# A change to a kernel

A Trainium2 kernel in Tile for eight cores. Each change is traced through the code before it is run; then its result is given, and at the end why.

## The inputs

From the reference program:

~~~python
kernel_name = 'mk_recurrent_d1_jaxref_r8_5aaa19'
_drawn_inputs = setup_float32
def setup_float32(seed: int=0):
    np.random.seed(seed)
    _w = jnp.asarray
    def _L0_attn_setup():
        import jax, jax.numpy as jnp
        import numpy as np
        KEY_DIM = 128
        SCALE = KEY_DIM ** (-0.5)
        key = jax.random.key(0)
        k1, k2, k3, k4 = jax.random.split(key, 4)
        B, S, E = (4, 256, 128)
        x = jax.random.normal(k1, (B, S, E), dtype=jnp.float32)
        WQ = jax.random.normal(k2, (KEY_DIM, E), dtype=jnp.float32) * E ** (-0.5)
        WK = jax.random.normal(k3, (KEY_DIM, E), dtype=jnp.float32) * E ** (-0.5)
        WV = jax.random.normal(k4, (KEY_DIM, E), dtype=jnp.float32) * E ** (-0.5)
        return {'x': x, 'WQ': WQ, 'WK': WK, 'WV': WV}
    _L0_attn_in = _L0_attn_setup()
    def _L0_ffn_setup():
        import jax, jax.numpy as jnp
        import numpy as np
        EPS = 1e-06
        N_EXPERTS = 8
        def _rms_norm(x, scale, eps=EPS):
            mean_sq = jnp.mean(x.astype(jnp.float32) ** 2, axis=-1, keepdims=True)
            s = scale.astype(jnp.float32) * jax.lax.rsqrt(mean_sq + eps)
            return x * s.astype(x.dtype)
        def _dist2(x, y):
            nx = jnp.sum(x ** 2, axis=-1)[..., :, None]
            ny = jnp.sum(y ** 2, axis=-1)[..., None, :]
            return nx + ny - 2.0 * (x @ y.T)
        key = jax.random.key(0)
        ks = jax.random.split(key, 5)
        dim, hidden, E = (128, 256, N_EXPERTS)
        x = jax.random.normal(ks[0], (4, 256, dim), dtype=jnp.float32)
        scale = jnp.ones((dim,), dtype=jnp.float32)
        centroids = jax.random.normal(ks[1], (E, dim), dtype=jnp.float32)
        up_w = jax.random.normal(ks[2], (E, dim, hidden * 2), dtype=jnp.float32) * dim ** (-0.5)
        down_w = jax.random.normal(ks[3], (E, hidden, dim), dtype=jnp.float32) * hidden ** (-0.5)
        return {'x': x, 'scale': scale, 'centroids': centroids, 'up_w': up_w, 'down_w': down_w}
    _L0_ffn_in = _L0_ffn_setup()
    _d = {'L0_attn_x': _L0_attn_in['x'], 'L0_attn_WQ': _L0_attn_in['WQ'], 'L0_attn_WK': _L0_attn_in['WK'], 'L0_attn_WV': _L0_attn_in['WV'], 'L0_ffn_scale': _L0_ffn_in['scale'], 'L0_ffn_centroids': _L0_ffn_in['centroids'], 'L0_ffn_up_w': _L0_ffn_in['up_w'], 'L0_ffn_down_w': _L0_ffn_in['down_w']}
    _x0 = _d['L0_attn_x']
    _d['L0_attn_x'] = jax.random.normal(jax.random.fold_in(jax.random.key(0), 1), (4, 512, 128), dtype=_x0.dtype)
    del _x0
    return _d
def setup_float32(seed=0):
    import zlib
    import numpy as np
    out = dict(_drawn_inputs(seed))
    spreads = {'L0_ffn_scale': (1.0, 0.2)}
    factors = {}
    for name, (base, spread) in spreads.items():
        noise = np.random.default_rng([zlib.crc32(name.encode()), seed]).standard_normal(out[name].shape)
        drawn = base * np.exp(spread * noise) if base else spread * noise
        out[name] = jnp.asarray(drawn.astype(out[name].dtype))
    for name, factor in factors.items():
        out[name] = (out[name] * factor).astype(out[name].dtype)
    return out
def setup_inputs():
    return {k: jnp.asarray(v).astype(jnp.bfloat16) for k, v in setup_float32(0).items()}
~~~

## The kernel

This version passes the check below.

~~~python
from contextlib import ExitStack
import concourse.bass as bass
import concourse.tile as tile
from concourse import mybir
from concourse.libnrt import PhysicalAddress
from concourse.replica_groups import get_dma_mask_from_physical
BF = mybir.dt.bfloat16
F32 = mybir.dt.float32
ALU = mybir.AluOpType
ACT = mybir.ActivationFunctionType
AX = mybir.AxisListType
NEG = -1.0e30
SCALE = 128.0 ** -0.5
def input_shard_spec():
    return {"L0_attn_x": (("core_a", "core_b"), None, None)}
def kernel(tc, ins, outs):
    nc = tc.nc
    x, out = ins["L0_attn_x"], outs[0]
    wq, wk, wv = ins["L0_attn_WQ"], ins["L0_attn_WK"], ins["L0_attn_WV"]
    scale, cent = ins["L0_ffn_scale"], ins["L0_ffn_centroids"]
    up, down = ins["L0_ffn_up_w"], ins["L0_ffn_down_w"]
    mm = nc.tensor.matmul
    dve, act, gp, pe = nc.vector, nc.scalar, nc.gpsimd, nc.tensor
    with ExitStack() as es:
        pool = es.enter_context(tc.sbuf_pool(name="sb", bufs=1))
        ps = es.enter_context(tc.psum_pool(name="ps", bufs=1))
        def sb(shape, dt, name):
            return pool.tile(shape, dt, name=name)
        def bank(tag, name, dt=F32):
            return ps.tile([128, 512 if dt == F32 else 1024], dt, name=name, tag=tag)
        def fl(ap):
            return ap.rearrange("p a b -> p (a b)")
        every = [sb([128, 8, 128], BF, f"every{i}") for i in range(2)]
        res = [sb([128, 128], BF, f"res{i}") for i in range(2)]
        with tc.manual_schedule():
            x_sb = sb([128, 4, 128], BF, "x_sb")
            cent_sb = sb([8, 128], BF, "cent_sb")
            sc_d = sb([128, 1], BF, "sc_d")
            wqk = sb([128, 2, 128], BF, "wqk")
            wv_sb = sb([128, 128], BF, "wv_sb")
            up_sb = sb([128, 8, 512], BF, "up_sb")
            dn_sb = sb([128, 8, 2, 128], BF, "dn_sb")
            nc.sync.dma_start(out=x_sb[:], in_=x.rearrange("b (p j) e -> p (b j) e", p=128))
            act.preload_act_table_set("natural_log_exp_and_others")
            act.dma_start(out=sc_d[:], in_=scale.rearrange("(d o) -> d o", o=1))
            nc.sync.dma_start(out=cent_sb[:], in_=cent[:, :])
            act.dma_start(out=wqk[:, 0, :], in_=wq[:, :])
            nc.sync.dma_start(out=wqk[:, 1, :], in_=wk[:, :])
            nc.sync.dma_start(out=up_sb[:, 0:4], in_=up[0:4].rearrange("e d h -> d e h"))
            nc.sync.dma_start(out=wv_sb[:], in_=wv[:, :])
            nc.sync.dma_start(out=up_sb[:, 4:8], in_=up[4:8].rearrange("e d h -> d e h"))
            nc.sync.dma_start(out=dn_sb[:], in_=down.rearrange("e (p k) d -> p e k d", k=2))
            one = sb([128, 128], BF, "one")
            dve.memset(one[:], 1.0)
            zero = sb([128, 128], BF, "zero")
            dve.memset(zero[:], 0.0)
            cneg = sb([128, 128], F32, "cneg")
            dve.memset(cneg[:], -1.0 / 128)
            hneg = sb([128, 128], F32, "hneg")
            dve.memset(hneg[:], -0.5)
            eps = sb([128, 2], F32, "eps")
            dve.memset(eps[:, 0:1], 1e-5)
            dve.memset(eps[:, 1:2], 1e-11)
            V = sb([128, 4, 129], BF, "V")
            dve.memset(V[:, :, 128:129], 1.0)
            vpar = dve.partition_id() % 2
            ident = sb([128, 128], BF, "ident")
            gp.affine_select(out=ident[:], in_=one[:], pattern=[[1, 128]], compare_op=ALU.is_equal, fill=0.0, base=0, channel_multiplier=-1)
            mS = sb([128, 3, 128], BF, "mS")
            mT = sb([128, 3, 128], BF, "mT")
            for k, op in ((0, ALU.is_gt), (1, ALU.is_ge)):
                gp.affine_select(out=mS[:, k], in_=zero[:], pattern=[[-1, 128]], compare_op=op, fill=NEG, base=0, channel_multiplier=1)
            cmat = sb([128, 128], F32, "cmat")
            gp.affine_select(out=cmat[:], in_=cneg[:], pattern=[[1, 128]], compare_op=ALU.not_equal, fill=1.0 - 1.0 / 128, base=0, channel_multiplier=-1)
            for k, op in ((0, ALU.is_gt), (1, ALU.is_ge)):
                gp.affine_select(out=mT[:, k], in_=zero[:], pattern=[[1, 128]], compare_op=op, fill=NEG, base=0, channel_multiplier=-1)
            scf = sb([128, 1], F32, "scf")
            gp.tensor_copy(scf[:], sc_d[:])
            own = lambda i: bass.ds(vpar + 2 * i, 1)
            xv = x_sb[:].rearrange("p (i q) d -> p i q d", q=2)
            warm_t = bank("P2", "warm")
            def warm(n, w=512):
                for _ in range(n):
                    mm(warm_t[:, 0:w].rearrange("p (a b) -> p a b", b=128), lhsT=one[:], rhs=one[:].rearrange("p (a b) -> p a b", a=1).broadcast_to([128, w // 128, 128]), start=True, stop=True)
            warm(4)
            S = [bank(f"S{i}", f"S{i}") for i in range(2)]
            def prefill(dst, pair, kinds):
                for n, kd in enumerate(kinds):
                    mm(dst[:, 128 * n:128 * n + 128], lhsT=ident[:], rhs=pair[:, kd, :], start=(n == 0), stop=False, skip_group_check=True)
            xl = sb([128, 4, 128], BF, "xl")
            st = sb([128, 4, 6], F32, "st")
            mv = sb([128, 4, 2], F32, "mv")
            dve.tensor_copy(mS[:, 2], mS[:, bass.ds(vpar, 1), :])
            dve.bn_stats(out=st[:, 0], in_=x_sb[:, own(0), :])
            dve.bn_stats(out=st[:, 1], in_=x_sb[:, own(1), :])
            dve.bn_aggr(out=mv[:, 0], in_=st[:, 0])
            dve.tensor_copy(xl[:, 0:2].rearrange("p i (q d) -> p i q d", q=1), xv[:, :, bass.ds(vpar, 1), :])
            dve.bn_aggr(out=mv[:, 1], in_=st[:, 1])
            prefill(S[0], mS, (1, 0, 2, 0))
            p_c = bank("P0", "p_c", BF)
            pe.transpose(p_c[:, 0:8], cent_sb[:], ident[0:8, 0:8])
            p_x = bank("P1", "p_x", BF)
            for i in range(2):
                pe.transpose(p_x[:, 128 * i:128 * i + 128], xl[:, i], ident[:])
            c2 = sb([128, 8], F32, "c2")
            dve.tensor_tensor(c2[:], p_c[:, 0:8], sc_d[:].broadcast_to([128, 8]), ALU.mult)
            dve.tensor_copy(xl[:, 2:4].rearrange("p i (q d) -> p i q d", q=1), xv[:, :, bass.ds(vpar * -1 + 1, 1), :])
            lnv = sb([128, 2, 4], F32, "lnv")
            rs = sb([128, 2, 4], F32, "rs")
            act.activation(lnv[:, 1, 0:2], mv[:, 0:2, 1], ACT.Ln, bias=eps[:, 1:2], scale=1.0 + 1e-6)
            act.activation(lnv[:, 0, 0:2], mv[:, 0:2, 1], ACT.Ln, bias=eps[:, 0:1])
            act.activation(rs[:, :, 0:2], lnv[:, :, 0:2], ACT.Exp, scale=-0.5)
            xoT = sb([128, 256], BF, "xoT")
            act.copy(xoT[:], p_x[:, 0:256])
            sq = sb([128, 8], F32, "sq")
            act.activation(sq[:], p_c[:, 0:8], ACT.Square)
            dve.bn_stats(out=st[:, 2], in_=xl[:, 2])
            p_m = bank("P2", "p_m")
            mm(p_m[:, 0:8], lhsT=cmat[:], rhs=c2[:], start=True, stop=True)
            p_a = bank("P4", "p_a")
            mm(p_a[:, 0:128], lhsT=wqk[:, 0], rhs=wqk[:, 1], start=True, stop=True)
            p_n = bank("P3", "p_n")
            mm(p_n[:, 0:8], lhsT=hneg[:], rhs=sq[:], start=True, stop=True)
            cT = sb([128, 2, 8], BF, "cT")
            dve.bn_stats(out=st[:, 3], in_=xl[:, 3])
            dve.tensor_copy(cT[:, 0], p_m[:, 0:8])
            for i in range(2, 4):
                dve.bn_aggr(out=mv[:, i], in_=st[:, i])
            dve.tensor_tensor(cT[:, 1], p_m[:, 0:8], cT[:, 0], ALU.subtract)
            cnb = sb([128, 8], F32, "cnb")
            act.copy(cnb[:], p_n[:, 0:8])
            act.activation(lnv[:, 0, 2:4], mv[:, 2:4, 1], ACT.Ln, bias=eps[:, 0:1])
            act.activation(rs[:, 0, 2:4], lnv[:, 0, 2:4], ACT.Exp, scale=-0.5)
            A = sb([128, 128], BF, "A")
            act.copy(A[:], p_a[:, 0:128])
            xn = sb([128, 4, 128], BF, "xn")
            def norm(j):
                dve.tensor_scalar(xn[:, j], xl[:, j], mv[:, j, 0:1], rs[:, 0, j:j + 1], ALU.subtract, ALU.mult)
            xr = sb([128, 2, 128], BF, "xr")
            for i in range(2):
                gp.tensor_scalar(xr[:, i], xl[:, i], mv[:, i, 0:1], rs[:, 1, i:i + 1], ALU.subtract, ALU.mult)
            p_l = bank("P5", "p_l")
            prefill(S[1], mS, (1, 1, 1, 2))
            for i in range(2):
                for k in range(2):
                    mm(p_l[:, 8 * i:8 * i + 8], lhsT=xoT[:, 128 * i:128 * i + 128], rhs=cT[:, k], start=(k == 0), stop=(k == 1))
            lg = sb([128, 2, 8], F32, "lg")
            lmax = sb([128, 2], F32, "lmax")
            oh = sb([128, 2, 8], BF, "oh")
            norm(0)
            for i in range(2):
                dve.scalar_tensor_tensor(lg[:, i], p_l[:, 8 * i:8 * i + 8], rs[:, 1, i:i + 1], cnb[:], ALU.mult, ALU.add)
            norm(1)
            dve.tensor_reduce(lmax[:], lg[:], AX.X, ALU.max)
            norm(2)
            for i in range(2):
                dve.tensor_scalar(oh[:, i], lg[:, i], lmax[:, i:i + 1], None, ALU.is_ge)
            norm(3)
            dve.tensor_copy(mT[:, 2], mT[:, bass.ds(vpar, 1), :])
            xnT = sb([128, 4, 128], BF, "xnT")
            xrT = sb([128, 2, 128], BF, "xrT")
            wvT = sb([128, 128], BF, "wvT")
            M = sb([128, 2, 8, 128], BF, "M")
            xre = sb([128, 2, 8, 128], BF, "xre")
            zT = sb([128, 256], BF, "zT")
            def mask_mm(pm, c0, i, e0, n):
                for k in range(n):
                    mm(pm[:, c0 + 128 * k:c0 + 128 * k + 128], lhsT=oh[:, i, e0 + k:e0 + k + 1].broadcast_to([128, 128]), rhs=ident[:], start=True, stop=True)
            def mask_copy(pm, c0, i, e0, n):
                act.copy(fl(M[:, i, e0:e0 + n]), pm[:, c0:c0 + 128 * n])
            def masked_in(i, e0, n):
                s_ = slice(e0, e0 + n)
                dve.tensor_tensor(xre[:, i, s_], xrT[:, i:i + 1].broadcast_to([128, n, 128]), M[:, i, s_], ALU.mult)
            p_w = bank("P1", "p_w", BF)
            pe.transpose(p_w[:, 0:128], wv_sb[:], ident[:])
            p_xn = bank("P0", "p_xn", BF)
            for j in range(2):
                pe.transpose(p_xn[:, 128 * j:128 * j + 128], xn[:, j], ident[:])
            p_r0 = bank("P2", "p_r0", BF)
            pe.transpose(p_r0[:, 0:128], xr[:, 0], ident[:])
            act.copy(fl(xnT[:, 0:2]), p_xn[:, 0:256])
            act.activation(xrT[:, 0], p_r0[:, 0:128], ACT.Copy, scale=scf[:])
            act.copy(wvT[:], p_w[:, 0:128])
            pma = bank("P3", "pma")
            pmb = bank("P4", "pmb")
            mask_mm(pma, 0, 0, 0, 2)
            mask_mm(pmb, 0, 0, 2, 2)
            p_z = bank("P5", "p_z")
            mm(p_z[:, 0:256], lhsT=A[:], rhs=fl(xnT[:, 0:2]), start=True, stop=True)
            mask_copy(pma, 0, 0, 0, 2)
            mask_copy(pmb, 0, 0, 2, 2)
            act.copy(zT[:], p_z[:, 0:256])
            masked_in(0, 0, 2)
            masked_in(0, 2, 2)
            p_xt = bank("P1", "p_xt", BF)
            for j in range(2, 4):
                pe.transpose(p_xt[:, 128 * j:128 * j + 128], xn[:, j], ident[:])
            act.copy(fl(xnT[:, 2:4]), p_xt[:, 256:512])
            pm = bank("P3", "pm1")
            mask_mm(pm, 0, 0, 4, 4)
            mask_copy(pm, 0, 0, 4, 4)
            masked_in(0, 4, 4)
            p_r1 = bank("P2", "p_r1", BF)
            pe.transpose(p_r1[:, 0:128], xr[:, 1], ident[:])
            act.activation(xrT[:, 1], p_r1[:, 0:128], ACT.Copy, scale=scf[:])
            ph = [None, None]
            def up_proj(i, h):
                for e in range(4 * h, 4 * h + 4):
                    for c in (2, 3, 0, 1):
                        v, k = divmod(c, 2)
                        mm(ph[i][:, 128 * c:128 * c + 128], lhsT=up_sb[:, e, 256 * v + k:256 * v + 256:2], rhs=xre[:, i, e], start=(e == 0 and c == 2), stop=(e == 7), skip_group_check=True)
            ph[0] = bank("P0", "h0")
            up_proj(0, 0)
            for i in range(2):
                mm(S[i][:], lhsT=zT[:, 128 * i:128 * i + 128], rhs=fl(xnT[:]), start=False, stop=True, skip_group_check=True)
            nmb = sb([128, 2], BF, "nmb")
            for i in range(2):
                dve.tensor_reduce(nmb[:, i:i + 1], S[i][:], AX.X, ALU.max, negate=True)
            for h, tag in ((0, "P4"), (1, "P1")):
                pm = bank(tag, f"pm{2 + h}")
                mask_mm(pm, 0, 1, 4 * h, 4)
                mask_copy(pm, 0, 1, 4 * h, 4)
                masked_in(1, 4 * h, 4)
            pT = sb([128, 4, 256], BF, "pT")
            T = [bank(("P2", "P3")[h], f"T{h}") for h in range(2)]
            for h in range(2):
                prefill(T[h], mT, ((1, 1, 0, 1), (2, 1, 0, 2))[h])
                for k in range(2):
                    mm(T[h][:, 256 * k:256 * k + 256], lhsT=xnT[:, 2 * h + k], rhs=zT[:], start=False, stop=False, skip_group_check=True)
            for h in range(2):
                for k in range(2):
                    for i in range(2):
                        c = 256 * k + 128 * i
                        mm(T[h][:, c:c + 128], lhsT=nmb[:, i:i + 1].broadcast_to([128, 128]), rhs=ident[:], start=False, stop=True, skip_group_check=True)
                act.activation(fl(pT[:, 2 * h:2 * h + 2]), T[h][:], ACT.Exp, scale=SCALE)
            act.preload_act_table(ACT.Silu)
            up_proj(0, 1)
            pv = bank("S0", "pv")
            for j in range(4):
                mm(pv[:, 128 * j:128 * j + 128], lhsT=xnT[:, j], rhs=wvT[:], start=True, stop=True)
            dve.tensor_copy(V[:, :, 0:128], pv[:].rearrange("p (a b) -> p a b", a=4))
            sg = sb([128, 2, 256], BF, "sg")
            ac = sb([128, 2, 2, 128], BF, "ac")
            ae = sb([128, 2, 8, 2, 128], BF, "ae")
            py = [None, None]
            g = sb([128, 2, 128], BF, "g")
            o_sb = sb([128, 2, 128], BF, "o_sb")
            rinv = sb([128, 2], F32, "rinv")
            def masked_act(eng, i, q):
                in0 = ac[:, i].rearrange("p (o k) t -> p o k t", o=1).broadcast_to([128, 2, 2, 128])
                in1 = M[:, i, 2 * q:2 * q + 2].rearrange("p e (o t) -> p e o t", o=1).broadcast_to([128, 2, 2, 128])
                eng.tensor_tensor(ae[:, i, 2 * q:2 * q + 2], in0, in1, ALU.mult)
            def activate(i):
                act.activation(sg[:, i], ph[i][:, 256:512], ACT.Silu)
                dve.tensor_tensor(fl(ac[:, i]), sg[:, i], ph[i][:, 0:256], ALU.mult)
                masked_act(gp, i, 3)
                for q in range(3):
                    masked_act(dve, i, q)
            def down_proj(i):
                mm(py[i][:, 0:128], lhsT=ident[:], rhs=xn[:, i], start=True, stop=False, skip_group_check=True)
                for e in range(8):
                    for k in range(2):
                        mm(py[i][:, 0:128], lhsT=ae[:, i, e, k], rhs=dn_sb[:, e, k], start=False, stop=(e == 7 and k == 1), skip_group_check=True)
            def attend(i):
                po = bank(("P4", "P1")[i], f"po{i}")
                for j in range(4):
                    mm(po[:, 0:129], lhsT=pT[:, j, 128 * i:128 * i + 128], rhs=V[:, j], start=(j == 0), stop=(j == 3))
                return po
            def attend_out(i, po):
                dve.reciprocal(rinv[:, i:i + 1], po[:, 128:129])
                act.activation(o_sb[:, i], po[:, 0:128], ACT.Copy, scale=rinv[:, i:i + 1])
            def finish(eng, i):
                act.activation(g[:, i], py[i][:, 0:128], ACT.Silu)
                eng.tensor_tensor(g[:, i], g[:, i], o_sb[:, i], ALU.mult)
                eng.tensor_tensor(res[i][:], g[:, i], xl[:, i], ALU.add)
            activate(0)
            ph[1] = bank("P5", "h1")
            up_proj(1, 0)
            po0 = attend(0)
            up_proj(1, 1)
            po1 = attend(1)
            py[0] = bank("S1", "py0")
            py[1] = bank("P0", "py1")
            activate(1)
            attend_out(0, po0)
            attend_out(1, po1)
            down_proj(0)
            finish(dve, 0)
            down_proj(1)
            finish(dve, 1)
        ov = out.rearrange("b (p i q) e -> i p b (q e)", p=128, i=2)
        with tc.collective(replica_groups=[list(range(8))], shared_outs=[t[:] for t in every], sems=2) as cc:
            for arm in tc.SwitchCoreId([mybir.EngineType.Pool, mybir.EngineType.SP], n=128):
                lgc = arm.logical
                base = lgc - lgc % 8
                r = lgc % 8
                k = int(arm)
                chip = range(k - k % 8, k - k % 8 + 8)
                dst = [q for q in chip if PhysicalAddress.from_phys(q).to_logical() == base][0]
                pa = PhysicalAddress.from_phys(dst)
                mask = get_dma_mask_from_physical(k, dst)
                n = sum(bin(get_dma_mask_from_physical(q, dst)).count("1") for q in chip)
                for i in range(2):
                    cc.remote_dma(every[i][:, r, :], res[i][:], remote_sem=cc.sems[i], pid=pa.pnc, routing_id=pa.rid, dma_engine_mask=mask)
                if r == 0:
                    for i in range(2):
                        cc.wait_inc(cc.sems[i], n, acquire=[every[i][:]])
                        nc.sync.dma_start(out=ov[i], in_=every[i][:].rearrange("p (b q) e -> p b (q e)", b=4))
~~~

## The check

Each version is built for the chip and then run in the instruction-level simulator with its race detector on. The run must end, and the outputs must be finite and agree with the reference within bounds. A version can fail by a data race, a semaphore race, a deadlock, NaN or inf, wrong values, a read of memory that it has not written, or a refusal by the build. The simulator fills memory that was never written with NaN and refuses most reads of bytes that still belong to an earlier tile. Tile gives a tile its slot at its first write; tiles of one tag take their slots in the order in which the code first writes them, while other ready work may be reordered; a deadlock over slots is found when the kernel is built.

## Change 1, to the kernel above

~~~diff
--- before.py
+++ after.py
@@ -79,14 +79,15 @@
             own = lambda i: bass.ds(vpar + 2 * i, 1)
             xv = x_sb[:].rearrange("p (i q) d -> p i q d", q=2)
             warm_t = bank("P2", "warm")
-            def warm(n, w=512):
+            def warm(n, w=512, wt=None):
                 for _ in range(n):
-                    mm(warm_t[:, 0:w].rearrange("p (a b) -> p a b", b=128), lhsT=one[:], rhs=one[:].rearrange("p (a b) -> p a b", a=1).broadcast_to([128, w // 128, 128]), start=True, stop=True)
+                    mm((wt or warm_t)[:, 0:w].rearrange("p (a b) -> p a b", b=128), lhsT=one[:], rhs=one[:].rearrange("p (a b) -> p a b", a=1).broadcast_to([128, w // 128, 128]), start=True, stop=True)
             warm(4)
             S = [bank(f"S{i}", f"S{i}") for i in range(2)]
-            def prefill(dst, pair, kinds):
+            def prefill(dst, pair, kinds, n0=0):
                 for n, kd in enumerate(kinds):
-                    mm(dst[:, 128 * n:128 * n + 128], lhsT=ident[:], rhs=pair[:, kd, :], start=(n == 0), stop=False, skip_group_check=True)
+                    c = 128 * (n0 + n)
+                    mm(dst[:, c:c + 128], lhsT=ident[:], rhs=pair[:, kd, :], start=(c == 0), stop=False, skip_group_check=True)
             xl = sb([128, 4, 128], BF, "xl")
             st = sb([128, 4, 6], F32, "st")
             mv = sb([128, 4, 2], F32, "mv")
@@ -97,13 +98,17 @@
             dve.tensor_copy(xl[:, 0:2].rearrange("p i (q d) -> p i q d", q=1), xv[:, :, bass.ds(vpar, 1), :])
             dve.bn_aggr(out=mv[:, 1], in_=st[:, 1])
             prefill(S[0], mS, (1, 0, 2, 0))
+            warm(1, 256)
             p_c = bank("P0", "p_c", BF)
             pe.transpose(p_c[:, 0:8], cent_sb[:], ident[0:8, 0:8])
+            warm(1, 256)
             p_x = bank("P1", "p_x", BF)
             for i in range(2):
                 pe.transpose(p_x[:, 128 * i:128 * i + 128], xl[:, i], ident[:])
             c2 = sb([128, 8], F32, "c2")
             dve.tensor_tensor(c2[:], p_c[:, 0:8], sc_d[:].broadcast_to([128, 8]), ALU.mult)
+            sq = sb([128, 8], F32, "sq")
+            act.activation(sq[:], p_c[:, 0:8], ACT.Square)
             dve.tensor_copy(xl[:, 2:4].rearrange("p i (q d) -> p i q d", q=1), xv[:, :, bass.ds(vpar * -1 + 1, 1), :])
             lnv = sb([128, 2, 4], F32, "lnv")
             rs = sb([128, 2, 4], F32, "rs")
@@ -112,15 +117,13 @@
             act.activation(rs[:, :, 0:2], lnv[:, :, 0:2], ACT.Exp, scale=-0.5)
             xoT = sb([128, 256], BF, "xoT")
             act.copy(xoT[:], p_x[:, 0:256])
-            sq = sb([128, 8], F32, "sq")
-            act.activation(sq[:], p_c[:, 0:8], ACT.Square)
             dve.bn_stats(out=st[:, 2], in_=xl[:, 2])
-            p_m = bank("P2", "p_m")
+            p_m = bank("P5", "p_m")
             mm(p_m[:, 0:8], lhsT=cmat[:], rhs=c2[:], start=True, stop=True)
+            p_n = bank("P3", "p_n")
+            mm(p_n[:, 0:8], lhsT=hneg[:], rhs=sq[:], start=True, stop=True)
             p_a = bank("P4", "p_a")
             mm(p_a[:, 0:128], lhsT=wqk[:, 0], rhs=wqk[:, 1], start=True, stop=True)
-            p_n = bank("P3", "p_n")
-            mm(p_n[:, 0:8], lhsT=hneg[:], rhs=sq[:], start=True, stop=True)
             cT = sb([128, 2, 8], BF, "cT")
             dve.bn_stats(out=st[:, 3], in_=xl[:, 3])
             dve.tensor_copy(cT[:, 0], p_m[:, 0:8])
@@ -139,8 +142,8 @@
             xr = sb([128, 2, 128], BF, "xr")
             for i in range(2):
                 gp.tensor_scalar(xr[:, i], xl[:, i], mv[:, i, 0:1], rs[:, 1, i:i + 1], ALU.subtract, ALU.mult)
-            p_l = bank("P5", "p_l")
             prefill(S[1], mS, (1, 1, 1, 2))
+            p_l = bank("P2", "p_l")
             for i in range(2):
                 for k in range(2):
                     mm(p_l[:, 8 * i:8 * i + 8], lhsT=xoT[:, 128 * i:128 * i + 128], rhs=cT[:, k], start=(k == 0), stop=(k == 1))
@@ -150,12 +153,12 @@
             norm(0)
             for i in range(2):
                 dve.scalar_tensor_tensor(lg[:, i], p_l[:, 8 * i:8 * i + 8], rs[:, 1, i:i + 1], cnb[:], ALU.mult, ALU.add)
-            norm(1)
-            dve.tensor_reduce(lmax[:], lg[:], AX.X, ALU.max)
-            norm(2)
+            for i in range(2):
+                dve.tensor_reduce(lmax[:, i:i + 1], lg[:, i], AX.X, ALU.max)
             for i in range(2):
                 dve.tensor_scalar(oh[:, i], lg[:, i], lmax[:, i:i + 1], None, ALU.is_ge)
-            norm(3)
+            for j in range(1, 4):
+                norm(j)
             dve.tensor_copy(mT[:, 2], mT[:, bass.ds(vpar, 1), :])
             xnT = sb([128, 4, 128], BF, "xnT")
             xrT = sb([128, 2, 128], BF, "xrT")
@@ -163,130 +166,137 @@
             M = sb([128, 2, 8, 128], BF, "M")
             xre = sb([128, 2, 8, 128], BF, "xre")
             zT = sb([128, 256], BF, "zT")
-            def mask_mm(pm, c0, i, e0, n):
+            def mask_mm(pm, i, e0, n):
                 for k in range(n):
-                    mm(pm[:, c0 + 128 * k:c0 + 128 * k + 128], lhsT=oh[:, i, e0 + k:e0 + k + 1].broadcast_to([128, 128]), rhs=ident[:], start=True, stop=True)
-            def mask_copy(pm, c0, i, e0, n):
-                act.copy(fl(M[:, i, e0:e0 + n]), pm[:, c0:c0 + 128 * n])
+                    mm(pm[:, 128 * k:128 * k + 128], lhsT=oh[:, i, e0 + k:e0 + k + 1].broadcast_to([128, 128]), rhs=ident[:], start=True, stop=True)
+            def mask_copy(pm, i, e0, n):
+                act.copy(fl(M[:, i, e0:e0 + n]), pm[:, 0:128 * n])
             def masked_in(i, e0, n):
                 s_ = slice(e0, e0 + n)
                 dve.tensor_tensor(xre[:, i, s_], xrT[:, i:i + 1].broadcast_to([128, n, 128]), M[:, i, s_], ALU.mult)
+            warm(3, 128, p_m)
             p_w = bank("P1", "p_w", BF)
             pe.transpose(p_w[:, 0:128], wv_sb[:], ident[:])
+            p_r0 = bank("P5", "p_r0", BF)
+            pe.transpose(p_r0[:, 0:128], xr[:, 0], ident[:])
+            act.activation(xrT[:, 0], p_r0[:, 0:128], ACT.Copy, scale=scf[:])
+            pma = bank("P3", "pma")
+            pmb = bank("P4", "pmb")
+            mask_mm(pma, 0, 0, 2)
+            mask_mm(pmb, 0, 2, 2)
+            mask_copy(pma, 0, 0, 2)
+            mask_copy(pmb, 0, 2, 2)
             p_xn = bank("P0", "p_xn", BF)
             for j in range(2):
                 pe.transpose(p_xn[:, 128 * j:128 * j + 128], xn[:, j], ident[:])
-            p_r0 = bank("P2", "p_r0", BF)
-            pe.transpose(p_r0[:, 0:128], xr[:, 0], ident[:])
             act.copy(fl(xnT[:, 0:2]), p_xn[:, 0:256])
-            act.activation(xrT[:, 0], p_r0[:, 0:128], ACT.Copy, scale=scf[:])
+            pm1 = bank("P3", "pm1")
+            mask_mm(pm1, 0, 4, 4)
+            masked_in(0, 0, 2)
+            masked_in(0, 2, 2)
             act.copy(wvT[:], p_w[:, 0:128])
-            pma = bank("P3", "pma")
-            pmb = bank("P4", "pmb")
-            mask_mm(pma, 0, 0, 0, 2)
-            mask_mm(pmb, 0, 0, 2, 2)
             p_z = bank("P5", "p_z")
             mm(p_z[:, 0:256], lhsT=A[:], rhs=fl(xnT[:, 0:2]), start=True, stop=True)
-            mask_copy(pma, 0, 0, 0, 2)
-            mask_copy(pmb, 0, 0, 2, 2)
-            act.copy(zT[:], p_z[:, 0:256])
-            masked_in(0, 0, 2)
-            masked_in(0, 2, 2)
             p_xt = bank("P1", "p_xt", BF)
             for j in range(2, 4):
                 pe.transpose(p_xt[:, 128 * j:128 * j + 128], xn[:, j], ident[:])
+            mask_copy(pm1, 0, 4, 4)
+            act.copy(zT[:], p_z[:, 0:256])
             act.copy(fl(xnT[:, 2:4]), p_xt[:, 256:512])
-            pm = bank("P3", "pm1")
-            mask_mm(pm, 0, 0, 4, 4)
-            mask_copy(pm, 0, 0, 4, 4)
             masked_in(0, 4, 4)
+            ph = {}
+            def up_proj(i, k, e0):
+                for e in range(e0, e0 + 4):
+                    for v in (1, 0):
+                        mm(ph[i, k][:, 128 * v:128 * v + 128], lhsT=up_sb[:, e, 256 * v + k:256 * v + 256:2], rhs=xre[:, i, e], start=(e == 0 and v == 1), stop=(e == 7), skip_group_check=True)
+            ph[0, 0] = bank("P0", "h00")
+            up_proj(0, 0, 0)
+            pm2 = bank("P4", "pm2")
+            mask_mm(pm2, 1, 0, 4)
             p_r1 = bank("P2", "p_r1", BF)
             pe.transpose(p_r1[:, 0:128], xr[:, 1], ident[:])
             act.activation(xrT[:, 1], p_r1[:, 0:128], ACT.Copy, scale=scf[:])
-            ph = [None, None]
-            def up_proj(i, h):
-                for e in range(4 * h, 4 * h + 4):
-                    for c in (2, 3, 0, 1):
-                        v, k = divmod(c, 2)
-                        mm(ph[i][:, 128 * c:128 * c + 128], lhsT=up_sb[:, e, 256 * v + k:256 * v + 256:2], rhs=xre[:, i, e], start=(e == 0 and c == 2), stop=(e == 7), skip_group_check=True)
-            ph[0] = bank("P0", "h0")
-            up_proj(0, 0)
             for i in range(2):
                 mm(S[i][:], lhsT=zT[:, 128 * i:128 * i + 128], rhs=fl(xnT[:]), start=False, stop=True, skip_group_check=True)
             nmb = sb([128, 2], BF, "nmb")
             for i in range(2):
                 dve.tensor_reduce(nmb[:, i:i + 1], S[i][:], AX.X, ALU.max, negate=True)
-            for h, tag in ((0, "P4"), (1, "P1")):
-                pm = bank(tag, f"pm{2 + h}")
-                mask_mm(pm, 0, 1, 4 * h, 4)
-                mask_copy(pm, 0, 1, 4 * h, 4)
-                masked_in(1, 4 * h, 4)
-            pT = sb([128, 4, 256], BF, "pT")
-            T = [bank(("P2", "P3")[h], f"T{h}") for h in range(2)]
-            for h in range(2):
-                prefill(T[h], mT, ((1, 1, 0, 1), (2, 1, 0, 2))[h])
-                for k in range(2):
-                    mm(T[h][:, 256 * k:256 * k + 256], lhsT=xnT[:, 2 * h + k], rhs=zT[:], start=False, stop=False, skip_group_check=True)
-            for h in range(2):
-                for k in range(2):
-                    for i in range(2):
-                        c = 256 * k + 128 * i
-                        mm(T[h][:, c:c + 128], lhsT=nmb[:, i:i + 1].broadcast_to([128, 128]), rhs=ident[:], start=False, stop=True, skip_group_check=True)
-                act.activation(fl(pT[:, 2 * h:2 * h + 2]), T[h][:], ACT.Exp, scale=SCALE)
+            mask_copy(pm2, 1, 0, 4)
+            pm3 = bank("P1", "pm3")
+            mask_mm(pm3, 1, 4, 4)
+            mask_copy(pm3, 1, 4, 4)
+            ph[0, 1] = bank("P5", "h01")
+            up_proj(0, 1, 0)
+            masked_in(1, 0, 4)
+            masked_in(1, 4, 4)
+            pT = sb([128, 2, 4, 128], BF, "pT")
+            T = [bank(("P2", "P3")[i], f"T{i}") for i in range(2)]
+            for i in range(2):
+                prefill(T[i], mT, ((1, 0, 2, 0), (1, 1, 1, 2))[i])
+                for j in range(4):
+                    mm(T[i][:, 128 * j:128 * j + 128], lhsT=xnT[:, j], rhs=zT[:, 128 * i:128 * i + 128], start=False, stop=False, skip_group_check=True)
+            up_proj(0, 0, 4)
+            for i in range(2):
+                for j in range(4):
+                    mm(T[i][:, 128 * j:128 * j + 128], lhsT=nmb[:, i:i + 1].broadcast_to([128, 128]), rhs=ident[:], start=False, stop=True, skip_group_check=True)
+                act.activation(fl(pT[:, i]), T[i][:], ACT.Exp, scale=SCALE)
             act.preload_act_table(ACT.Silu)
-            up_proj(0, 1)
+            up_proj(0, 1, 4)
             pv = bank("S0", "pv")
             for j in range(4):
                 mm(pv[:, 128 * j:128 * j + 128], lhsT=xnT[:, j], rhs=wvT[:], start=True, stop=True)
             dve.tensor_copy(V[:, :, 0:128], pv[:].rearrange("p (a b) -> p a b", a=4))
-            sg = sb([128, 2, 256], BF, "sg")
+            sg = sb([128, 2, 2, 128], BF, "sg")
             ac = sb([128, 2, 2, 128], BF, "ac")
-            ae = sb([128, 2, 8, 2, 128], BF, "ae")
+            ae = sb([128, 2, 2, 8, 128], BF, "ae")
             py = [None, None]
             g = sb([128, 2, 128], BF, "g")
             o_sb = sb([128, 2, 128], BF, "o_sb")
             rinv = sb([128, 2], F32, "rinv")
-            def masked_act(eng, i, q):
-                in0 = ac[:, i].rearrange("p (o k) t -> p o k t", o=1).broadcast_to([128, 2, 2, 128])
-                in1 = M[:, i, 2 * q:2 * q + 2].rearrange("p e (o t) -> p e o t", o=1).broadcast_to([128, 2, 2, 128])
-                eng.tensor_tensor(ae[:, i, 2 * q:2 * q + 2], in0, in1, ALU.mult)
-            def activate(i):
-                act.activation(sg[:, i], ph[i][:, 256:512], ACT.Silu)
-                dve.tensor_tensor(fl(ac[:, i]), sg[:, i], ph[i][:, 0:256], ALU.mult)
-                masked_act(gp, i, 3)
-                for q in range(3):
-                    masked_act(dve, i, q)
-            def down_proj(i):
+            def masked_act(eng, i, k, e0, n):
+                eng.tensor_tensor(ae[:, i, k, e0:e0 + n], ac[:, i, k:k + 1].broadcast_to([128, n, 128]), M[:, i, e0:e0 + n], ALU.mult)
+            def activate(i, k):
+                act.activation(sg[:, i, k], ph[i, k][:, 128:256], ACT.Silu)
+                dve.tensor_tensor(ac[:, i, k], sg[:, i, k], ph[i, k][:, 0:128], ALU.mult)
+                masked_act(gp, i, k, 6, 2)
+                masked_act(dve, i, k, 0, 4)
+                masked_act(dve, i, k, 4, 2)
+            def skip_add(i):
                 mm(py[i][:, 0:128], lhsT=ident[:], rhs=xn[:, i], start=True, stop=False, skip_group_check=True)
+            def down_proj(i, k):
                 for e in range(8):
-                    for k in range(2):
-                        mm(py[i][:, 0:128], lhsT=ae[:, i, e, k], rhs=dn_sb[:, e, k], start=False, stop=(e == 7 and k == 1), skip_group_check=True)
-            def attend(i):
-                po = bank(("P4", "P1")[i], f"po{i}")
+                    mm(py[i][:, 0:128], lhsT=ae[:, i, k, e], rhs=dn_sb[:, e, k], start=False, stop=(e == 7 and k == 1), skip_group_check=True)
+            def attend(i, tag):
+                po = bank(tag, f"po{i}")
                 for j in range(4):
-                    mm(po[:, 0:129], lhsT=pT[:, j, 128 * i:128 * i + 128], rhs=V[:, j], start=(j == 0), stop=(j == 3))
-                return po
-            def attend_out(i, po):
+                    mm(po[:, 0:129], lhsT=pT[:, i, j], rhs=V[:, j], start=(j == 0), stop=(j == 3))
                 dve.reciprocal(rinv[:, i:i + 1], po[:, 128:129])
                 act.activation(o_sb[:, i], po[:, 0:128], ACT.Copy, scale=rinv[:, i:i + 1])
             def finish(eng, i):
                 act.activation(g[:, i], py[i][:, 0:128], ACT.Silu)
                 eng.tensor_tensor(g[:, i], g[:, i], o_sb[:, i], ALU.mult)
                 eng.tensor_tensor(res[i][:], g[:, i], xl[:, i], ALU.add)
-            activate(0)
-            ph[1] = bank("P5", "h1")
-            up_proj(1, 0)
-            po0 = attend(0)
-            up_proj(1, 1)
-            po1 = attend(1)
-            py[0] = bank("S1", "py0")
-            py[1] = bank("P0", "py1")
-            activate(1)
-            attend_out(0, po0)
-            attend_out(1, po1)
-            down_proj(0)
+            activate(0, 0)
+            ph[1, 0] = bank("P4", "h10")
+            up_proj(1, 0, 0)
+            up_proj(1, 0, 4)
+            activate(0, 1)
+            ph[1, 1] = bank("P1", "h11")
+            attend(0, "S1")
+            up_proj(1, 1, 0)
+            up_proj(1, 1, 4)
+            activate(1, 0)
+            attend(1, "S0")
+            py[0] = bank("P0", "py0")
+            skip_add(0)
+            down_proj(0, 0)
+            down_proj(0, 1)
             finish(dve, 0)
-            down_proj(1)
+            activate(1, 1)
+            py[1] = bank("P5", "py1")
+            skip_add(1)
+            down_proj(1, 0)
+            down_proj(1, 1)
             finish(dve, 1)
         ov = out.rearrange("b (p i q) e -> i p b (q e)", p=128, i=2)
         with tc.collective(replica_groups=[list(range(8))], shared_outs=[t[:] for t in every], sems=2) as cc:
~~~

### Trace

1. Hunks in order.
 - `warm` gains `wt`; `prefill` gains `n0` and starts on `c == 0`.
 - Two `warm(1, 256)` calls write warm_t (P2) around p_c's transpose; `sq` moves up beside `c2`.
 - p_m moves from P2 to P5, p_n goes ahead of p_a, and p_l moves from P5 to P2.
 - `lmax` is reduced per i, and norms 1 to 3 follow `oh`.
 - Mask helpers lose `c0`; `warm(3, 128, p_m)` is added; p_r0 goes to P5; the mask, z and transpose blocks are reordered.
 - `ph` becomes a dict of four banks: h00 P0, h01 P5, h10 P4, h11 P1.
 - T is split by query tile i; pT becomes `[128, 2, 4, 128]`; sg and ae are re-laid.
 - The tail is rebuilt: `activate(i, k)`, `skip_add`, `down_proj(i, k)`; po0 in S1, po1 in S0, py0 in P0, py1 in P5.

2. `warm`. For w=256 the output `warm_t[:, 0:256]` becomes [128,2,128] and rhs broadcasts to [128,2,128]. For w=128 both are [128,1,128]. Could `warm(3, 128, p_m)` destroy p_m before it is used? Both readers, `dve.tensor_copy(cT[:, 0], p_m[:, 0:8])` and the subtract into `cT[:, 1]`, come earlier in code. Tile records the write-after-read and makes the PE wait. Nothing reads p_m afterwards, so the overwritten values reach no output.

3. `prefill` with n0=0: c runs 0, 128, 256, 384 and start is true only at 0, exactly as `n == 0` gave. The Trainium skill's PSUM page says a `first_mm` clears the bits of the whole bank and a later matmul without it overwrites where the bit is clear; so columns 128 to 511 are overwritten on their first write.

4. Tag chains. Does any tile's first write precede a predecessor's last access?
 - P0: p_c (read by c2, sq), p_xn (read by `act.copy(fl(xnT[:, 0:2]), ...)`), h00 (last read in `activate(0, 0)`), py0 (first written by `skip_add(0)`, later).
 - P1: p_x (xoT), p_w (wvT copy), p_xt (first written after that copy), pm3 (after the xnT 2:4 copy), h11 (after `mask_copy(pm3, ...)`).
 - P2: warm_t (last written by the second `warm(1, 256)`), p_l (read by both lg), p_r1 (read by xrT 1), T0.
 - P3: p_n (cnb), pma, pm1 (after pma's mask_copy), T1 (after pm1's mask_copy).
 - P4: p_a (A), pmb, pm2, h10 (after `mask_copy(pm2, ...)`).
 - P5: p_m (last touched by the three warms), p_r0, p_z (zT), h01 (after the zT copy), py1 (after `activate(0, 1)`).
 - S0: S0 (nmb 0), pv (V copy), po1. S1: S1 (nmb 1), po0.
 Every chain runs forward in code order, so code order is itself a legal schedule with no slot cycle. Eight tags make eight banks.

5. p_c is read by DVE for `c2` and by ACT for `sq`, now adjacent. Can the two reads collide in one bank? The PSUM page counts read against read as a collision, so the suspicion is real on the chip. Tile's bank tracker serializes any same-bank pair of two engines within a tensor, which orders these reads. The same tracking covers po0 and po1, where `o_sb` additionally needs `rinv`. For ph, the DVE multiply needs `sg` from the Silu first.

6. Router. `tensor_reduce(lmax[:, i:i + 1], lg[:, i], ...)` reduces [128,8] to [128,1]; `oh[:, i]` compares with that column. The values equal those of the joint reduce. Norms 1 to 3 still precede every transpose that reads them; xn[:, 2:4] uses `rs[:, 0, 2:4]`, written before.

7. Masks. pma fills M[:,0,0:2], pmb M[:,0,2:4], pm1 M[:,0,4:8]; pm2 and pm3 fill M[:,1,0:4] and M[:,1,4:8]. Each `masked_in` follows its copies and its xrT. `up_proj(0, 0, 0)` reads xre[:,0,0:4]; `up_proj(0, 0, 4)` reads 4:8, written by `masked_in(0, 4, 4)`. No block is read unwritten.

8. Up projection. Before, block c=2v+k held slice `256v+k::2`; now bank (i,k) holds v=0 at 0:128 and v=1 at 128:256. First matmul: e=0, v=1, start true, clearing the bank; e=0, v=0 finds clear bits and overwrites. e=4 has start false and adds; e=7 ends. Matmuls issued between the halves go to other banks (P1, P2, P3, P4, S0, S1), so no `first_mm` clears P0 or P5 midway. `activate` applies Silu to 128:256 and multiplies by 0:128, the same gate and value halves.

9. Scores. Old kinds by (j,i): T0 gave j0:(1,1), j1:(0,1); T1 gave j2:(2,1), j3:(0,2). For i=0 down j that is 1,0,2,0; for i=1 it is 1,1,1,2. The new tuples match both. Block (i,j) is lhsT=xnT[:, j], rhs=zT of tile i, so keys are on partitions and queries on columns. The `nmb` matmul with ident puts query q's maximum in column q. Exp of T[i] lands in pT[:, i], and attend uses pT[:, i, j] with V[:, j]. mT[:, 2] is copied before the prefill.

10. Down projection. `masked_act` shapes: ac[:, i, k:k+1] is [128,1,128], broadcast to n. GpSimd writes e 6 and 7, DVE 0 to 3 and 4 to 5, so all eight exist and no two engines overlap; all operands are in SBUF, legal for GpSimd. `dn_sb[:, e, k]` holds hidden row 2p+k, matching slice `k::2`. `skip_add` starts the bank, sixteen matmuls follow, and stop falls at k=1, e=7.

11. Tail order. PE: up_proj(1,0), attend 0, up_proj(1,1), attend 1, py0, py1. `attend(0, "S1")` needs V and pT, both earlier. ACT and DVE reach `attend`'s outputs after activations whose matmuls the PE issued earlier, so no engine waits on work queued behind itself. `finish(dve, 0)` needs o_sb 0 and py0, both earlier in code. The `res`, collective and semaphore lines are untouched, and ACT's Exp still precedes the Silu preload.

12. Space. sg, ac, ae and pT keep their byte counts, with no new SBUF tile.

13. No fault stands. The riskiest new access is the split accumulation in h00 and h01, left open while other groups start; it closes because those groups hold other banks and only `e == 0 and v == 1` starts. Second is the warm overwrite of p_m, closed by the two earlier cT reads. The forecast is a clean run, with residual doubt about builder checks alone.

Verdict before the run: it passes the check (chance of passing: 89 in 100).

### Result

The version passed the check.

## Why change 1 passed

A near version deadlocked:

~~~text
concourse.bass_interp.DeadlockException: Deadlock detected!
Tile p_l_226 (needed by I-227, InstMatmult from kernel.py::149) is waiting for a slot of tag 'P2' of pool 'ps' (bufs=1); all of that tag's slots are held by warm_160.
If the tiles on a line above must be live at the same time, raise bufs= for their tag or give some of them another tag.
Core 0, ins I-228, InstMatmult from kernel.py::149 deadlocked waiting for instruction I-227, InstMatmult from kernel.py::149 to start in instruction I-228
Core 0, ins I-229, InstMatmult from kernel.py::149 deadlocked waiting for instruction I-228, InstMatmult from kernel.py::149 to start in instruction I-229
[cut]
~~~

From that version to this one:

~~~diff
--- before.py
+++ after.py
@@ -80,7 +80,7 @@
             xv = x_sb[:].rearrange("p (i q) d -> p i q d", q=2)
             warm_t = bank("P2", "warm")
-            def warm(n, w=512):
+            def warm(n, w=512, wt=None):
                 for _ in range(n):
-                    mm(warm_t[:, 0:w].rearrange("p (a b) -> p a b", b=128), lhsT=one[:], rhs=one[:].rearrange("p (a b) -> p a b", a=1).broadcast_to([128, w // 128, 128]), start=True, stop=True)
+                    mm((wt or warm_t)[:, 0:w].rearrange("p (a b) -> p a b", b=128), lhsT=one[:], rhs=one[:].rearrange("p (a b) -> p a b", a=1).broadcast_to([128, w // 128, 128]), start=True, stop=True)
             warm(4)
             S = [bank(f"S{i}", f"S{i}") for i in range(2)]
@@ -175,5 +175,5 @@
                 s_ = slice(e0, e0 + n)
                 dve.tensor_tensor(xre[:, i, s_], xrT[:, i:i + 1].broadcast_to([128, n, 128]), M[:, i, s_], ALU.mult)
-            warm(3, 128)
+            warm(3, 128, p_m)
             p_w = bank("P1", "p_w", BF)
             pe.transpose(p_w[:, 0:128], wv_sb[:], ident[:])
~~~

The place that could most easily have broken is tag P2, which has one slot. The change moves p_l into it with `p_l = bank("P2", "p_l")`, behind warm_t. The three extra warm matmuls stand later in the code, after p_l's matmuls and its reads into `lg`. They are written `warm(3, 128, p_m)`, so they go to p_m, the P5 tile. warm_t's last access is therefore the second `warm(1, 256)`, before p_l's first write, and P2 can pass on. p_m may take the late writes: its readers, `dve.tensor_copy(cT[:, 0], p_m[:, 0:8])` and the subtract into `cT[:, 1]`, come earlier, and P5's next tile, p_r0, is first written after the warms.

The near version wrote `warm(3, 128)`, which lands in warm_t. The slot then stayed with warm_t until matmuls queued behind p_l's own, while p_l waited for the slot. The message says this: p_l_226 waits for tag 'P2', "held by warm_160". The rule, from the message and the stated slot behaviour, is that with bufs=1, where `tc.manual_schedule()` keeps an engine in written order as here, that engine's last access to a tile must come in the code before its first write of the tag's next tile. The build found that deadlock, so no program reached a chip.

The trace in hindsight. The forecast was right. Step 4 decided it: P2 runs "warm_t (last written by the second `warm(1, 256)`), p_l", and P5 has p_m "last touched by the three warms" before p_r0. The P2 half of that is exactly what the near version broke. Step 2 looked at the same `warm(3, 128, p_m)` line only for overwritten data and did not say that its third argument keeps P2 free. Recounted: eight tags, sixteen down matmuls per tile, and the mask kinds 1,0,2,0 and 1,1,1,2 all agree with the code. Step 8's list of banks is incomplete: `up_proj(0, 1, 0)` writes P5 between the halves of h00, and `up_proj(0, 0, 4)` writes P0 between the halves of h01. Neither clears the other's bank, so the step's conclusion stands. The pass settles step 13's doubt about builder checks. It settles nothing about bank collisions on the chip in step 5, which rest on Tile's same-bank ordering; not run there.

To carry over. When a change moves a tile into a one-slot PSUM tag, or adds a late write through a helper bound to an old tile, check that every access to the tag's earlier tile comes before the new tile's first write.
